# A change to a kernel

A Trainium2 kernel in raw Bass. Each change is traced through the code before it is run; then its result is given, and at the end why.

## The inputs

The reference program's inputs, by name, type and shape:

~~~text
x: float32 [3125, 32]
src: int32 [50000]
dst: int32 [50000]
edge_attr_3: float32 [50000, 3]
edge_weight: float32 [50000]
node_vec: float32 [3125]
L1_gnn_alpha1: float32 [1]
L1_gnn_alpha2: float32 [1]
L1_gnn_alpha3: float32 [1]
L1_gnn_alpha4: float32 [1]
L2_gnn_conv_w: float32 [3, 8, 32, 32]
L2_gnn_conv_b: float32 [3, 8, 32]
L2_gnn_wc: float32 [3, 3, 32]
L2_gnn_bg: float32 [3, 4, 32]
L3_gnn_stn1_w: float32 [125, 1, 64]
L3_gnn_stn1_b: float32 [64]
L3_gnn_stn2_w: float32 [125, 64, 64]
L3_gnn_stn2_b: float32 [64]
L3_gnn_stn3_w: float32 [64, 64]
L3_gnn_stn3_b: float32 [64]
L3_gnn_stn4_w: float32 [64, 3]
L3_gnn_stn4_b: float32 [3]
L3_gnn_conv_w: float32 [125, 32, 32]
L3_gnn_conv_b: float32 [32]
~~~

## The kernel

This version passes the check below. Parts that the changes do not touch are left out, as marked.

~~~python
from contextlib import ExitStack
import numpy as np
import concourse.bass as bass
from concourse import mybir
ALU = mybir.AluOpType
ACT = mybir.ActivationFunctionType
AX = mybir.AxisListType
F32 = mybir.dt.float32
F16 = mybir.dt.float16
BF16 = mybir.dt.bfloat16
I32 = mybir.dt.int32
P = 128
D = 32
SPLITS = 3
EPS = 1e-5
ITERS = 4
KS = 5
CELLS = KS - 1
NODE_ROWS = CELLS * CELLS * KS
def gnn_kernel(nc, x, src, dst, edge_attr, edge_weight, node_vec, alpha1, alpha2, alpha3, alpha4,
               conv_w, conv_b, wc, bg, stn1_w, stn1_b, stn2_w, stn2_b, stn3_w, stn3_b, stn4_w,
               stn4_b, sconv_w, sconv_b, out):
    N = x.shape[0]
    E = src.shape[0]
    LAYERS = conv_w.shape[0]
    H = stn2_w.shape[1]
    NP = 125
    NJ = N // NP
    assert NP * NJ == N and H == 2 * D
    U = 8
    B = U // 2
# ... lines 32 to 35 left out
    BANK = 512
    CHUNKS = [(c, min(BANK, N - c)) for c in range(0, N, BANK)]
    M = SPLITS * D + 1
    NOH = 4
    G = -(-(E + P * NJ) // (P * U)) * U
    GTURNS = G // U
# ... lines 42 to 48 stand in the diff
    ROUNDS = 1 + ITERS
# ... lines 50 to 55 stand in the diff
            return ctx.enter_context(nc.sbuf_tensor(name, shape, dt))
        def sem(name):
            return ctx.enter_context(nc.semaphore(name))
        tab_feat = nc.dram_tensor("tab_feat", (N, D), F32).ap()
        tab_t = nc.dram_tensor("tab_t", (N, 4), F32).ap()
        tab_z = [nc.dram_tensor(f"tab_z_{n}", (N * NODE_ROWS, 4 * c), F32).ap() for n, c in enumerate((H, D))]
        adj = nc.dram_tensor("adj", (NJ, NP, N), F32).ap()
        rows_dram = nc.dram_tensor("rows_dram", (P * G + T, PC), F32).ap()
        PS = ctx.enter_context(nc.psum_tensor("PS", [P, 8 * BANK], F32))
# ... lines 65 to 69 left out
        pay = sb("pay", [P, G, PC])
        basis = sb("basis", [P, G, 8])
        row2 = sb("row2", [P, 2, G], I32)
        dstg = sb("dstg", [P, G])
        block_of = sb("block_of", [1, G], I32)
        first_of = sb("first_of", [1, NJ + 1], I32)
        iota16 = sb("iota16", [P, N + 1], F16)
        iota_q = sb("iota_q", [P, NP])
# ... lines 78 to 81 left out
        fold = sb("fold", [M, D + 1])
# ... lines 83 to 89 stand in the diff
        oh = arena[:, 0:NOH * OHW].bitcast(BF16).rearrange("p (s n) -> p s n", s=NOH)
# ... lines 91 to 103 stand in the diff
        HC0 = HB0 + 2 * B * KS * KS
# ... lines 105 to 111 stand in the diff
        parts = sb("parts", [P, U, M + 1], BF16)
        pslot = sb("pslot", [P, 2, B, PC])
        slots = sb("slots", [P, 2, 2, B], I32)
# ... lines 115 to 118 left out
        accA = acc[0:NP, 0:N]
        pay0 = acc[:, 0:PC * T].rearrange("p (t c) -> p t c", c=PC)
        pos_i = sb("pos_i", [P, T], I32)
        xs, hs, cur = (sb(n, [NP, NJ, D]) for n in ("xs", "hs", "cur"))
# ... lines 123 to 141 stand in the diff
        gate_b = sb("gate_b", [NP, LAYERS, 3, D])
# ... lines 143 to 147 left out
        b1, b2, b3 = sb("b1", [NP, H]), sb("b2", [NP, H]), sb("b3", [NP, H])
        b4, bc = sb("b4", [NP, 3]), sb("bc", [NP, D])
        def tmp(width, at):
            return arena[0:NP, at:at + NJ * width].rearrange("p (j d) -> p j d", j=NJ)
        tmpA, tmpB = tmp(H, 0), tmp(H, NJ * H)
# ... lines 153 to 157 left out
        loaded_z = sem("loaded_z")
# ... lines 159 to 164 left out
        blocks_ready = sem("blocks_ready")
# ... lines 166 to 174 left out
        hat_sum = sem("hat_sum")
        gmsg_ready, gmsg_done = sem("gmsg_ready"), sem("gmsg_done")
# ... lines 177 to 180 left out
        gsum_done = sem("gsum_done")
# ... lines 182 to 186 left out
        table_built, table_stored = sem("table_built"), sem("table_stored")
        rows_ready = sem("rows_ready")
        edges_ready = sem("edges_ready")
        gathered = [sem(f"gathered{b}") for b in range(2)]
        raw_free = sem("raw_free")
        dve_loop = sem("dve_loop")
# ... lines 193 to 198 left out
        agg_copied = sem("agg_copied")
# ... lines 200 to 203 left out
        z_mm = sem("z_mm")
        z_dve, z_act = sem("z_dve"), sem("z_act")
        z_stored = [sem(f"z_stored{h}") for h in range(2)]
# ... lines 207 to 209 left out
        def gate(eng, name, s, value):
            eng.wait_ge(s, value)
# ... lines 212 to 219 stand in the diff
        n_rows = n_landed = n_raw = 0
        per_batch = {s: 16 * B * (2 if s[0] == "grouped" else 1) for s in GATHERS}
        for s in GATHERS:
            order[s], landed0[s], raw0[s] = n_rows, n_landed, n_raw
# ... lines 224 to 232 left out
        def _(sp):
            for h in range(2):
                sp.sem_inc(z_stored[h], 32)
            sp.sem_inc(a_stored, 32)
# ... lines 237 to 247 left out
            sp.dma_start(xs[:], node_rows(x)).then_inc(loaded, 16)
# ... lines 249 to 252 left out
            sp.dma_start(grouped_dram, pay[:].rearrange("p g c -> p (g c)")).then_inc(holes_stored, 16)
# ... lines 254 to 263 left out
            sp.dma_start(w4[:], stn4_w).then_inc(loaded_w, 16)
# ... lines 265 to 275 stand in the diff
                    for n in range(RING):
                        sp.wait_ge(a_used, k * NJ + RING * i + n + 1)
                        for p0, p1 in ((0, 112), (112, NP)):
# ... lines 279 to 303 stand in the diff
            sp.wait_ge(out_stored, 16)
# ... lines 305 to 366 left out
        def _(pe):
# ... lines 368 to 389 left out
            def transposes(view, width):
                n_tr[0] += 1
                pe.wait_ge(tr_ready, n_tr[0])
                for j in range(NJ):
                    c = BANK * (j // 4) + NP * (j % 4)
                    mm = pe.transpose(PS[0:width, c:c + NP], view[:, j, :], ident[0:NP, 0:NP])
                mm.then_inc(tr_done, 1)
            def products(lhs, rhs, cout, per_bank):
                n_mm[0] += 1
                pe.wait_ge(mm_ready, n_mm[0])
                for j in range(NJ):
                    c = BANK * (j // per_bank) + cout * (j % per_bank)
                    mm = pe.matmul(PS[0:NP, c:c + cout], lhs[:, NP * j:NP * j + NP], rhs,
                                   start=True, stop=True)
# ... lines 404 to 410 stand in the diff
                with pe.Fori(0, TURNS) as i:
                    for b in range(2):
                        pe.wait_ge(parts_ready, 2 * TURNS * k + 2 * i + b + 1)
                        for u in range(b * B, b * B + B):
                            pe.wait_ge(onehot_ready, t0 + U * i + u + 1)
                            for c, w in CHUNKS:
                                mm = pe.matmul(PS[0:M, c:c + w], parts[:, u, 0:M], oh[:, u % NOH, c:c + w],
                                               start=False, stop=False, skip_group_check=True)
                            mm.then_inc(tile_done, 1)
                for c, w in CHUNKS:
                    mm = pe.matmul(PS[0:M, c:c + w], zeros_l[:, 0:M], iota16[:, c:c + w], start=False, stop=True)
                mm.then_inc(sum_done, 1)
                pe.wait_ge(sum_copied, 2 * (ROUNDS + k + 1))
# ... lines 424 to 426 left out
                mm.then_inc(fold_done, 1)
            def adjacency():
                pe.sem_inc(ahot_used, 2)
                pe.wait_ge(blocks_ready, 1)
                pe.wait_ge(agg_copied, 1)
                with pe.Fori(0, NJ) as j:
# ... lines 433 to 437 left out
                    with pe.Fori(g0, g1) as g:
                        pe.wait_ge(ahot_ready, g + 1)
                        for c, w in CHUNKS:
                            mm = pe.matmul(PS[0:NP, c:c + w], srch2[:, bass.ds((g % 2) * P, NP)],
                                           oh2[:, bass.ds((g % 2) * 2 * OHW + c, w)],
                                           start=False, stop=True, skip_group_check=True)
                        mm.then_inc(ahot_used, 1)
# ... lines 445 to 451 stand in the diff
                        pe.wait_ge(a_loaded[n], 32 * (k * (NJ // RING) + i) + 32)
                        for m, c, w in DPARTS:
                            o = PS[D * (m % 4):D * (m % 4) + D, (m // 4) * BANK:(m // 4) * BANK + w]
# ... lines 455 to 461 stand in the diff
                    c = BANK * (j // 12) + 40 * (j % 12)
                    mm = pe.transpose(PS[0:NP, c:c + D], acc[0:D, j:N:NJ], ident[0:D, 0:D])
                mm.then_inc(fold_done, 1)
            def group_of(turn):
# ... lines 466 to 479 stand in the diff
                        pe.wait_ge(hat_ready, 2 * i + b + 1)
                        for u in range(B):
# ... lines 482 to 501 stand in the diff
                    c = (2 + 4 * (q % 2)) * BANK + u * P
                    mm = pe.transpose(PS[0:NP, c:c + P], grq[:, q % 2, u, :], ident[:, :])
                mm.then_inc(hot_turned, 1)
            def source_offsets(i, q):
                group = nc.values_load_multi_w_load_instructions(
                    block_of[0:1, bass.ds(B * i + B * q, B)], engines=(mybir.EngineType.PE,), min_val=0,
                    max_val=NJ - 1)[1]
                pe.wait_ge(hot_copied, i + q + 1)
                for u in range(B):
                    c = (3 + 4 * (q % 2)) * BANK + 4 * u
                    mm = pe.matmul(PS[:, c:c + 4], hotT[:, q % 2, u * P:(u + 1) * P],
                                   t4f[:, bass.ds(group[u] * 4, 4)], start=True, stop=True)
                mm.then_inc(tsrc_ready, 1)
            def build(n):
                width = (H, D)[n]
                pe.wait_ge(loaded_z, 16 * (n + 1))
                wz = wbuf if n == 0 else \
                    wbuf[0:D].rearrange("i k o -> i (k o)")[:, 0:KS ** 3 * D].rearrange("i (k o) -> i k o", o=D)
                per = BANK // width
                with pe.Fori(0, NJ) as j:
                    pe.wait_ge(z_in, NJ * n + j + 1)
                    for plane in range(KS):
                        if plane >= 1:
                            pe.wait_ge(z_dve, CELLS * (NJ * n + j) + max(plane - 1, 0) + 1)
                        if plane != 1:
                            pe.wait_ge(z_act, CELLS * (NJ * n + j) + max(plane - 2, 0) + 1)
                        for k0 in range(0, KS * KS, per):
                            k1 = min(k0 + per, KS * KS)
                            c = (plane % 2) * ZBANKS * BANK + k0 * width
                            mm = pe.matmul(PS[0:NP, c:c + (k1 - k0) * width], hcur[0:width, :],
                                           wz[0:width, plane * KS * KS + k0:plane * KS * KS + k1, :],
                                           start=True, stop=True)
                        mm.then_inc(z_mm, 1)
                        if n == 1 and plane >= 1:
                            source_offsets(SIDE * j, plane - 1)
                        if n == 1 and plane < SIDE:
                            turn_sources(SIDE * j, plane)
                if n == 1:
                    for q in range(SIDE * NJ, 2 * GTURNS):
                        turn_sources(0, q)
                        source_offsets(0, q)
            for stage in STAGES:
# ... lines 544 to 552 left out
                elif stage[0] == "hats":
                    hat_sums()
                    transposes(hsum[:, :, 0:KS ** 3], KS ** 3)
# ... lines 556 to 569 stand in the diff
        @block.scalar
        def _(act):
            n_ax = [0]
            def unary(pairs):
                n_ax[0] += 1
                act.wait_ge(ax_ready, n_ax[0])
                for out_, in_, f in pairs:
                    ins = nc.scalar.activation(out_, in_, f)
                ins.then_inc(ax_done, 1)
            def root(n):
                act.wait_ge(var_ready, n)
                nc.scalar.activation(st[:, 1, :], st[:, 0, :], ACT.Sqrt).then_inc(std_ready, 1)
            def set_rows(stage):
                if stage[0] == "pass":
                    rows = [src_i]
                else:
                    rows = [row2[:, 0, :], row2[:, 1, :]]
                with act.Fori(0, turns_of[stage]) as i:
                    for b in range(2):
                        gate(act, "act", raw_free, raw0[stage] + 2 * i + b + 1)
# ... lines 590 to 595 stand in the diff
            def offset_rows(i, q):
                gate(act, "act", raw_free, raw0[("offsets", 1)] + i + q + 1)
                nc.scalar.copy(slots[:, q % 2, 0, :],
                               row2[:, 0, bass.ds(B * i + B * q, B)]).then_inc(rows_ready, 1)
            def hot_back(i, q):
                act.wait_ge(hot_turned, i + q + 1)
                c = (2 + 4 * (q % 2)) * BANK
                nc.scalar.copy(hotT[:, q % 2], PS[0:NP, c:c + BANK]).then_inc(hot_copied, 1)
            def build(n):
                width = (H, D)[n]
                if n == 1:
                    offset_rows(0, 0)
                with act.Fori(0, NJ) as j:
                    for plane in range(1, KS):
                        if n == 1:
                            hot_back(SIDE * j, plane - 1)
                            offset_rows(SIDE * j, plane)
                        act.wait_ge(z_mm, KS * (NJ * n + j) + plane + 2)
                        act.wait_ge(z_dve, CELLS * (NJ * n + j) + plane + 1)
                        for d2 in range(2):
                            cp = nc.scalar.copy(*corner(plane, plane - 1, 1, d2, width))
                        cp.then_inc(z_act, 1)
                if n == 1:
                    for q in range(SIDE * NJ, 2 * GTURNS):
                        hot_back(0, q)
                        if q + 1 < 2 * GTURNS:
                            offset_rows(0, q + 1)
            act.sem_inc(z_act, 1)
            act.wait_ge(pay_ready, 1)
            def hand_edges(i, first):
                for b in range(2):
# ... lines 627 to 630 left out
                    nc.scalar.copy(slots[:, b, 0, :], pos_i[:, at]).then_inc(pslot_ready, 1)
# ... lines 632 to 636 left out
            act.wait_ge(edges_ready, 1)
            root(1)
            unary([(st[:, 7:9, :], st[:, 5:7, :], ACT.Sqrt)])
            for stage in STAGES:
                if stage[0] == "adj":
                    with act.Fori(0, NJ) as j:
                        act.wait_ge(a_sum, j + 1)
                        act.wait_ge(a_stored, 32 * j + 32)
# ... lines 645 to 654 stand in the diff
                    cp.then_inc(sum_copied, 1)
                    if k == 0:
                        root(2)
                    if k == ROUNDS - 1:
                        root(3)
                elif stage[0] == "pass":
                    k = stage[1]
                    set_rows(stage)
                    copy_sums(k)
                    unary([(g3[:, :, 0, :], g3[:, :, 0, :], ACT.Sigmoid), (g3[:, :, 1, :], g3[:, :, 1, :], ACT.Tanh)])
                    unary([(g3[:, :, 2, :], g3[:, :, 2, :], ACT.Sigmoid), (tmpA[:, :, 0:D], tmpB[:, :, 0:D], ACT.Tanh)])
                    if k == PASSES - 1:
                        root(4)
                elif stage[0] == "build":
                    build(0)
# ... lines 670 to 684 stand in the diff
            chain = [0]
            def link(ins):
                chain[0] += 1
                ins.then_inc(dve_chain, 1)
                dve.wait_ge(dve_chain, chain[0])
            def signal(s):
                dve.sem_inc(s, 1)
            TT = lambda o, a, b_, op: link(V.tensor_tensor(o, a, b_, op))
            TS = lambda o, a, s1, op0, s2=None, op1=None: link(
                V.tensor_scalar(o, a, s1, s2, op0, op1) if op1 is not None else V.tensor_scalar(o, a, s1, None, op0))
            CP = lambda o, a: link(V.tensor_copy(o, a))
            dve.sem_inc(dve_loop, 1)
            dve.sem_inc(hat_done, 2)
            dve.sem_inc(gmsg_done, 2)
            dve.sem_inc(z_dve, 1)
            dve.sem_inc(raw_free, 2)
# ... lines 701 to 798 left out
            with dve.Fori(0, TURNS) as i:
                for b in range(2):
                    at = bass.ds(U * i + b * B, B)
                    dve.wait_ge(qval_free, 2 * i + b + 1)
                    V.tensor_tensor(oneq[:, b], dst_q[:, at].unsqueeze(2).broadcast_to([P, B, NP]), qb, ALU.is_equal)
                    V.tensor_tensor(oner[:, b], dst_r[:, at].unsqueeze(2).broadcast_to([P, B, NJ]), rb,
                                    ALU.is_equal).then_inc(dve_loop, 1)
                    dve.wait_ge(dve_loop, 2 * NJ + 1 + 2 * i + b + 1)
                    V.tensor_tensor(qval[:, b], oner[:, b].unsqueeze(3).broadcast_to([P, B, NJ, 3]),
                                    val[:, at, :].unsqueeze(2).broadcast_to([P, B, NJ, 3]),
                                    ALU.mult).then_inc(qval_ready, 1)
# ... lines 810 to 816 stand in the diff
                TT(tB, tA, tA, ALU.mult)
                link(V.tensor_reduce(v, tB, AX.X, ALU.add))
                TS(v, v, 1.0 / D, ALU.mult, EPS, ALU.add)
# ... lines 820 to 824 left out
            def bcn(col, width=D):
                return col.unsqueeze(2).broadcast_to([NP, NJ, width])
            def adjacency():
                dve.sem_inc(a_copied, 2)
                signal(agg_copied)
                with dve.Fori(0, NJ) as j:
                    g0, g1 = nc.values_load_multi_w_load_instructions(
                        first_of[0:1, bass.ds(j, 2)], engines=(mybir.EngineType.DVE,), min_val=0, max_val=G)[1]
                    with dve.Fori(g0, g1) as g:
# ... lines 834 to 836 left out
                        V.tensor_scalar(oh2[:, bass.ds((g % 2) * 2 * OHW, N + 1)], iota16[:], dstg[:, bass.ds(g, 1)],
                                        None, ALU.is_equal).then_inc(ahot_ready, 1)
# ... lines 839 to 842 left out
            def dense_round(k):
# ... lines 844 to 849 stand in the diff
                cp.then_inc(sum_copied, 1)
# ... lines 851 to 855 left out
            DI, DW, DW2, RC, BI = 9, 10, 4, 11, 3
# ... lines 857 to 895 left out
            def transposed(width):
                signal(tr_ready)
                n_tr[0] += 1
                dve.wait_ge(tr_done, n_tr[0])
                CP(hT[0:width, 0:24 * NP].rearrange("c (a n) -> c a n", a=6),
                   PS[0:width, 0:6 * BANK].rearrange("c (a n) -> c a n", a=6)[:, :, 0:4 * NP])
                CP(hT[0:width, 24 * NP:25 * NP], PS[0:width, 6 * BANK:6 * BANK + NP])
            def product(to, cout, per_bank, bias):
                signal(mm_ready)
                n_mm[0] += 1
                dve.wait_ge(mm_done, n_mm[0])
                for a in range(0, NJ, per_bank):
                    n = min(per_bank, NJ - a)
                    c = BANK * (a // per_bank)
                    got = PS[0:NP, c:c + n * cout].rearrange("p (j d) -> p j d", d=cout)
                    if bias is None:
                        CP(to[:, a:a + n, :], got)
                    else:
                        TT(to[:, a:a + n, :], got, bias.unsqueeze(1).broadcast_to([NP, n, cout]), ALU.add)
            def bias_of(b_):
                return b_[:].unsqueeze(1).broadcast_to([NP, NJ, H])
# ... lines 917 to 920 left out
            def elu(v):
                TS(tmpA, v, 0.0, ALU.min)
                asked()
                TS(v, v, 0.0, ALU.max, -1.0, ALU.add)
                TT(v, v, tmpB, ALU.add)
# ... lines 926 to 936 left out
            def spline_basis(ps):
                pos, i0, one = knots(ps)
                q12 = arena[:, 9 * G:13 * G].rearrange("p (t q) -> p t q", q=4)
                rowf = arena[:, 13 * G:14 * G]
                side = (one, pos)
                for q in range(4):
                    TT(q12[:, :, q], side[q // 2][:, :, 0], side[q % 2][:, :, 1], ALU.mult)
                for g in range(2):
                    TT(basis[:, :, 4 * g:4 * g + 4], q12, side[g][:, :, 2:3].broadcast_to([P, G, 4]), ALU.mult)
                link(V.scalar_tensor_tensor(rowf, i0[:, :, 0], float(CELLS), i0[:, :, 1], ALU.mult, ALU.add))
                link(V.scalar_tensor_tensor(rowf, rowf, float(KS), i0[:, :, 2], ALU.mult, ALU.add))
                link(V.scalar_tensor_tensor(rowf, pay[:, :, 2], float(NODE_ROWS), rowf, ALU.mult, ALU.add))
                CP(row2[:, 0, :], rowf)
                TS(rowf, rowf, 1.0, ALU.add)
                CP(row2[:, 1, :], rowf)
            def hat_messages():
# ... lines 953 to 966 left out
                with dve.Fori(0, GTURNS) as i:
                    for b in range(2):
# ... lines 969 to 972 left out
                        V.tensor_tensor(hat12[:, b].rearrange("p u (k l) -> p u k l", k=KS),
                                        hats[:, 0, at, :].unsqueeze(3).broadcast_to([P, B, KS, KS]),
                                        hats[:, 1, at, :].unsqueeze(2).broadcast_to([P, B, KS, KS]),
                                        ALU.mult).then_inc(dve_loop, 1)
                        dve.wait_ge(dve_loop, base + 2 * i + b + 1)
# ... lines 978 to 981 left out
                loop0[0] = base + 2 * GTURNS
                dve.wait_ge(hat_sum, 1)
# ... lines 984 to 1013 stand in the diff
            def offsets(i, q):
                s = ("offsets", 1)
                b = q % 2
                us = slice(b * B, b * B + B)
                dve.wait_ge(tsrc_ready, i + q + 1)
                dve.wait_ge(gathered[b], landed0[s] + per_batch[s] // 2 * i + per_batch[s] * (q // 2 + 1))
                c = (3 + 4 * b) * BANK
                V.tensor_tensor(pay[:, bass.ds(B * i + B * q, B), 6:9], rawt[:, us, 0:3],
                                PS[:, c:c + 4 * B].rearrange("p (u c) -> p u c", c=4)[:, :, 0:3],
                                ALU.subtract).then_inc(raw_free, 1)
            def build(n):
                width = (H, D)[n]
                if n == 1:
                    source_onehots(0, 0)
                with dve.Fori(0, NJ) as j:
                    gate(dve, "dve", z_mm, KS * (NJ * n + j) + 1)
                    V.tensor_copy(hcur[0:width, :], hT[0:width, bass.ds(NP * j, NP)]).then_inc(z_in, 1)
                    for c1 in range(CELLS):
                        dve.wait_ge(z_mm, KS * (NJ * n + j) + c1 + 2)
                        if c1 >= 1:
                            dve.wait_ge(z_act, CELLS * (NJ * n + j) + c1 + 1)
                        dve.wait_ge(z_stored[c1 % 2], 32 * (2 * (NJ * n + j) + c1 // 2) + 32)
                        for d2 in range(2):
                            cp = V.tensor_copy(*corner(c1, c1, 0, d2, width))
                        cp.then_inc(z_dve, 1)
                        if n == 1:
                            source_onehots(SIDE * j, c1 + 1)
                            offsets(SIDE * j, c1)
                if n == 1:
                    for q in range(SIDE * NJ, 2 * GTURNS):
                        if q + 1 < 2 * GTURNS:
                            source_onehots(0, q + 1)
                        offsets(0, q)
                for h in range(2):
                    dve.wait_ge(z_stored[h], 32 + 32 * 2 * NJ * (n + 1))
# ... lines 1049 to 1065 left out
                TT(gate_b[:, :, g, :], cb[:, :, m, :], cb[:, :, m + 1, :], ALU.add)
                TT(gate_b[:, :, g, :], gate_b[:, :, g, :], gbg[:, :, own, :], ALU.add)
# ... lines 1068 to 1073 stand in the diff
            TT(xs[:], xs[:], cur[:], ALU.add)
            layernorm(2)
            CP(cur[:], hs[:])
            for r in range(ITERS):
                dense_round(1 + r)
                TS(cur[:], agg[:, :, 0:D], alphas[0:NP, 0:1], ALU.mult)
# ... lines 1080 to 1085 stand in the diff
                TT(cur[:], cur[:], bcn(st[:, DW, :]), ALU.mult)
                signal(table_built)
# ... lines 1088 to 1095 left out
                TT(g3[:, :, 2, :], g3[:, :, 2, :], tmpB[:, :, 0:D], ALU.add)
                CP(tmpB[:, :, 0:D], cur[:])
                asked()
# ... lines 1099 to 1127 stand in the diff
            build(1)
            dve.wait_ge(raw_free, 2 + raw0[("offsets", 1)] + 2 * GTURNS)
            TT(pay[:, :, 3:6], pay[:, :, 3:6], pay[:, :, 6:9], ALU.add)
# ... lines 1131 to 1137 stand in the diff
            signal(out_ready)
# ... lines 1139 to 1155 left out
~~~

## The check

Each version is built for the chip and then run in the instruction-level simulator with its race detector on. The run must end, and the outputs must be finite and agree with the reference within bounds. A version can fail by a data race, a semaphore race, a deadlock, NaN or inf, wrong values, a read of memory that it has not written, or a refusal by the build. The simulator fills memory that was never written with NaN and refuses most reads of bytes that still belong to an earlier tile. The race detector takes semaphore waits and drains, with what follows from them, as order. Queue order serves between TensorE's matmuls and transposes, except in the row-tile case below; on another engine it does not order a compute instruction's write after an earlier compute instruction's read, whatever the distance. It also counts as data races, when nothing orders them, two engines on one PSUM bank and 32-partition quadrant, reads included; two matmuls from different row tiles of one tiling mode into one bank and quadrant; and two Pool instructions in which different Q7 cores both read or both write the same 16 partitions, the cores being counted from each operand's start partition. A wait on an engine's compute instruction covers its earlier compute instructions. Most reads of SBUF or PSUM bytes last written under another tensor's name are refused, padding included.

## Change 1, to the kernel above

~~~diff
--- before.py
+++ after.py
@@ -42,7 +42,6 @@
     PC = 9
     ZROWS = CELLS * KS
     ZS = ZROWS * 4 * H
-    SIDE = CELLS
     ZBANKS = 4
     KP1 = KS ** 3 + 1
     PASSES = LAYERS
@@ -50,6 +49,10 @@
     RING = 5
     DB = 448
     DPARTS = [(n, c, min(DB, N - c)) for n, c in enumerate(range(0, N, DB))]
+    SIDE = RING - 1
+    SLOTS = NJ // RING * SIDE
+    assert SIDE == CELLS and SIDE % 2 == 0 and 2 * GTURNS >= 2 + ROUNDS * SLOTS and GTURNS * 2 >= NJ * SIDE
+    GSUM0 = 4
     ctx = ExitStack()
     with ctx:
         def sb(name, shape, dt=F32):
@@ -83,7 +86,9 @@
         zeros_l = sb("zeros_l", [P, P], BF16)
         zeros_f = sb("zeros_f", [P, P])
         alphas = sb("alphas", [P, 4])
-        arena = sb("arena", [P, 2 * ZS])
+        arena = sb("arena", [P, max(2 * ZS, U * 8 * H + 2 * N)])
+        wb = sb("wb", [P, KS ** 3 * H])
+        hT = sb("hT", [P, NJ * NP])
         OHW = (N + 2) // 2
         oh2 = arena[:, 0:2 * OHW].bitcast(BF16)
         srch2 = arena[:, NOH * OHW:NOH * OHW + P].bitcast(BF16)
@@ -91,13 +96,12 @@
         RAW0 = NOH * OHW
         rawf = arena[:, RAW0:RAW0 + U * D].rearrange("p (u r) -> p u r", u=U)
         raw = arena[:, 0:U * 8 * H].rearrange("p (u r) -> p u r", u=U)
-        grq = arena[:, U * 8 * H:U * 8 * H + 2 * B * NP].rearrange("p (b u q) -> p b u q", b=2, u=B)
-        GM0 = U * 8 * H + 2 * B * NP
-        gmsg = arena[:, GM0:GM0 + 2 * B * H].rearrange("p (b u f) -> p b u f", b=2, u=B)
+        grq = wb[:, 2 * N:2 * N + 2 * B * NP].rearrange("p (b u q) -> p b u q", b=2, u=B)
+        gmsg = wb[:, 2 * N + 2 * B * NP:2 * N + 2 * B * (NP + H)].rearrange("p (b u f) -> p b u f", b=2, u=B)
         FREE0 = ZROWS * 4 * D
         rawt = arena[:, FREE0:FREE0 + U * 4].rearrange("p (u r) -> p u r", u=U)
         hotT = arena[0:NP, FREE0 + U * 4:FREE0 + U * 4 + 2 * BANK].rearrange("p (b n) -> p b n", b=2)
-        assert FREE0 + U * 4 + 2 * BANK <= U * 8 * H and GM0 <= ZS
+        assert FREE0 + U * 4 + 2 * BANK <= ZS
         hats = arena[:, 9 * G:24 * G].rearrange("p (c g k) -> p c g k", c=3, k=KS)
         HB0 = 0
         hat12 = arena[:, HB0:HB0 + 2 * B * KS * KS].rearrange("p (b u k) -> p b u k", b=2, u=B)
@@ -105,7 +109,7 @@
         hat123 = arena[:, HC0:HC0 + 2 * B * KP1].rearrange("p (b u k) -> p b u k", b=2, u=B)
         HQ0 = HC0 + 2 * B * KP1
         hatq = arena[:, HQ0:HQ0 + 2 * B * NP].rearrange("p (b u q) -> p b u q", b=2, u=B)
-        zs = arena[:, :].rearrange("p (h c) -> p h c", h=2)
+        zs = arena[:, 0:2 * ZS].rearrange("p (h c) -> p h c", h=2)
         oneq = arena[:, 0:2 * B * NP].rearrange("p (b u q) -> p b u q", b=2, u=B)
         oner = arena[:, 1000:1000 + 2 * B * NJ].rearrange("p (b u r) -> p b u r", b=2, u=B)
         qval = arena[:, 1200:1200 + 2 * B * NJ * 3].rearrange("p (b u r v) -> p b u r v", b=2, u=B, v=3)
@@ -123,19 +127,18 @@
         agg = sb("agg", [NP, NJ, D + 1])
         lcur = sb("lcur", [NP, RING, D])
         h64 = sb("h64", [NP, NJ, H])
-        hT = sb("hT", [P, NJ * NP])
         hcur = sb("hcur", [H, NP])
         scal = sb("scal", [NP, NJ, 3])
         nvec = sb("nvec", [NP, NJ])
         st = sb("st", [NP, 12, NJ])
         t4 = sb("t4", [NP, NJ, 4])
         t4f = t4[:].rearrange("p j c -> p (j c)")
-        wb = sb("wb", [P, KS ** 3 * H])
         wbuf = wb[0:H, :].rearrange("i (k o) -> i k o", o=H)
         hot_g = arena[:, 6 * T:6 * T + NJ * T // 2].bitcast(F16)
         run_g = wb[:, 0:NJ * T // 2].bitcast(F16)
         attr0 = wb[:, NJ * T // 2:NJ * T // 2 + 3 * T].rearrange("p (t c) -> p t c", c=3)
-        ring = [arena[0:NP, n * N:(n + 1) * N] for n in range(3)] + [wb[0:NP, n * N:(n + 1) * N] for n in range(2)]
+        ring = [arena[0:NP, U * 8 * H + n * N:U * 8 * H + (n + 1) * N] for n in range(2)] + \
+            [wb[0:NP, n * N:(n + 1) * N] for n in range(2)] + [hT[0:NP, 0:N]]
         st128 = sb("st128", [P, 6, NJ])
         hsum = arena[0:NP, 0:NJ * KP1].rearrange("p (j k) -> p j k", k=KP1)
         gate_w = sb("gate_w", [D, LAYERS, 3, D])
@@ -212,8 +215,8 @@
             eng.sem_inc(gate_pass[name], 1)
         def node_rows(ap):
             return ap.rearrange("(p j) d -> p j d", p=NP)
-        STAGES = [("adj", 0)] + [("dense", k) for k in range(ROUNDS)] + [("pass", k) for k in range(PASSES)]
-        STAGES += [("hats", 0), ("build", 0), ("grouped", 0), ("offsets", 1), ("grouped", 1)]
+        STAGES = [("adj", 0), ("hats", 0), ("build", 0)] + [("dense", k) for k in range(ROUNDS)] + [("grouped", 0)]
+        STAGES += [("pass", k) for k in range(PASSES)] + [("offsets", 1), ("grouped", 1)]
         GATHERS = [s for s in STAGES if s[0] in ("pass", "offsets", "grouped")]
         turns_of = {s: TURNS if s[0] == "pass" else GTURNS for s in GATHERS}
         order, landed0, raw0 = {}, {}, {}
@@ -265,11 +268,23 @@
             for b in range(2):
                 sp.wait_ge(scattered[b], 16 * B * TURNS)
             sp.dma_start(pay[:].rearrange("p g c -> p (g c)"), grouped_dram).then_inc(pay_loaded, 16)
+            sp.wait_ge(blocks_ready, 1)
+            sp.dma_start(wbuf[:], stn2_w.rearrange("k i o -> i k o")).then_inc(loaded_z, 16)
             with sp.Fori(0, NJ) as j:
                 sp.wait_ge(a_copied, 2 * j + 4)
                 for p0, p1 in ((0, 112), (112, NP)):
                     sp.dma_start(adj[bass.ds(j, 1), p0:p1].squeeze(0), accA[p0:p1]).then_inc(a_stored, 16)
+            def store_table(n, width):
+                zt = tab_z[n].rearrange("(p j c r) f -> j c p (r f)", p=NP, j=NJ, c=CELLS)
+                with sp.Fori(0, NJ) as j:
+                    for c1 in range(CELLS):
+                        sp.wait_ge(z_act, CELLS * (NJ * n + j) + c1 + 2)
+                        for p0, p1 in ((0, 112), (112, NP)):
+                            sp.dma_start(zt[bass.ds(j, 1), c1, p0:p1].squeeze(0),
+                                         zs[p0:p1, c1 % 2, 0:ZROWS * 4 * width]).then_inc(z_stored[c1 % 2], 16)
+            store_table(0, H)
             sp.wait_ge(a_stored, 32 * NJ + 32)
+            sp.wait_ge(edges_ready, 2)
             sp.sem_inc(a_used, RING)
             for k in range(ROUNDS):
                 with sp.Fori(0, NJ // RING) as i:
@@ -279,25 +294,14 @@
                             sp.dma_start(ring[n][p0:p1], adj[bass.ds(RING * i + n, 1), p0:p1].squeeze(0)
                                          ).then_inc(a_loaded[n], 16)
             sp.wait_ge(a_used, RING + NJ * ROUNDS)
-            sp.dma_start(wbuf[:], stn2_w.rearrange("k i o -> i k o")).then_inc(loaded_z, 16)
-            for k in range(PASSES):
-                sp.wait_ge(table_built, k + 1)
-                sp.dma_start(node_rows(tab_feat), cur[:]).then_inc(table_stored, 16)
-            def store_table(n, width):
-                zt = tab_z[n].rearrange("(p j c r) f -> j c p (r f)", p=NP, j=NJ, c=CELLS)
-                with sp.Fori(0, NJ) as j:
-                    for c1 in range(CELLS):
-                        sp.wait_ge(z_act, CELLS * (NJ * n + j) + c1 + 2)
-                        for p0, p1 in ((0, 112), (112, NP)):
-                            sp.dma_start(zt[bass.ds(j, 1), c1, p0:p1].squeeze(0),
-                                         zs[p0:p1, c1 % 2, 0:ZROWS * 4 * width]).then_inc(z_stored[c1 % 2], 16)
-            store_table(0, H)
-            sp.wait_ge(z_mm, KS * NJ + 1)
             sp.dma_start(wbuf[0:D].rearrange("i k o -> i (k o)")[:, 0:KS ** 3 * D]
                          .rearrange("i (k o) -> i k o", o=D),
                          sconv_w.rearrange("k i o -> i k o")).then_inc(loaded_z, 16)
-            sp.wait_ge(table_built, PASSES + 1)
+            sp.wait_ge(table_built, 1)
             sp.dma_start(node_rows(tab_t), t4[:]).then_inc(t_stored, 16)
+            for k in range(PASSES):
+                sp.wait_ge(table_built, k + 2)
+                sp.dma_start(node_rows(tab_feat), cur[:]).then_inc(table_stored, 16)
             store_table(1, D)
             sp.wait_ge(out_ready, 1)
             sp.dma_start(node_rows(out), xs[:]).then_inc(out_stored, 16)
@@ -404,7 +408,7 @@
                 mm.then_inc(mm_done, 1)
             def edge_pass(k):
                 t0 = k * T
-                pe.wait_ge(agg_copied, 2 + ROUNDS + k)
+                pe.wait_ge(agg_copied, 4 + ROUNDS + k)
                 for c, w in CHUNKS:
                     pe.matmul(PS[0:M, c:c + w], zeros_l[:, 0:M], iota16[:, c:c + w], start=True, stop=False)
                 s = ("pass", k)
@@ -445,7 +449,7 @@
                     pe.matmul(PS[0:1, 7 * BANK:7 * BANK + 1], zeros_l[:, 0:1], iota16[:, 0:1], start=True,
                               stop=True).then_inc(a_sum, 1)
             def dense_round(k):
-                pe.wait_ge(agg_copied, 2 + k)
+                pe.wait_ge(agg_copied, 4 + k)
                 with pe.Fori(0, NJ // RING) as i:
                     pe.wait_ge(lcur_ready, k * (NJ // RING) + i + 1)
                     for n in range(RING):
@@ -455,7 +459,9 @@
                             mm = pe.matmul(o, lcur[:, n, :], ring[n][:, c:c + w], start=False, stop=True,
                                            skip_group_check=True)
                         mm.then_inc(a_used, 1)
-                pe.matmul(PS[0:1, 7 * BANK:7 * BANK + 1], zeros_l[:, 0:1], iota16[:, 0:1], start=True,
+                        if n < SIDE:
+                            grouped_batch(SIDE * i + k * SLOTS, n)
+                pe.matmul(PS[0:1, 3 * BANK:3 * BANK + 1], zeros_l[:, 0:1], iota16[:, 0:1], start=True,
                           stop=True).then_inc(dense_done, 1)
                 pe.wait_ge(sum_copied, 2 * (k + 1))
                 for j in range(NJ):
@@ -466,14 +472,14 @@
                 return nc.values_load_multi_w_load_instructions(
                     block_of[0:1, bass.ds(U * turn, U)], engines=(mybir.EngineType.PE,), min_val=0,
                     max_val=NJ - 1)[1]
-            def zero_banks(first, last):
-                for c in range(0, 7 * BANK, BANK):
+            def zero_banks(b0, b1, first, last):
+                for c in range(b0 * BANK, b1 * BANK, BANK):
                     mm = pe.matmul(PS[0:NP, c:c + BANK], zeros_l[:, 0:NP], iota16[:, 0:BANK], start=first, stop=last)
                 return mm
             def hat_sums():
                 pe.wait_ge(blocks_ready, 1)
-                pe.wait_ge(agg_copied, 2 + ROUNDS + PASSES)
-                zero_banks(True, False)
+                pe.wait_ge(agg_copied, 2)
+                zero_banks(0, 7, True, False)
                 with pe.Fori(0, GTURNS) as i:
                     group = group_of(i)
                     for b in range(2):
@@ -482,20 +488,32 @@
                             mm = pe.matmul(PS[0:NP, bass.ds(group[b * B + u] * P, KP1)], hatq[:, b, u, :],
                                            hat123[:, b, u, :], start=False, stop=False, skip_group_check=True)
                         mm.then_inc(hat_done, 1)
-                zero_banks(False, True).then_inc(hat_sum, 1)
-            def grouped_pass(n):
-                width = (H, D)[n]
-                pe.wait_ge(agg_copied, 3 + ROUNDS + PASSES + n)
-                zero_banks(True, False)
+                zero_banks(0, 7, False, True).then_inc(hat_sum, 1)
+            def grouped_batch(i, q):
+                group = nc.values_load_multi_w_load_instructions(
+                    block_of[0:1, bass.ds(B * i + B * q, B)], engines=(mybir.EngineType.PE,), min_val=0,
+                    max_val=NJ - 1)[1]
+                pe.wait_ge(gmsg_ready, i + q + 1)
+                for u in range(B):
+                    mm = pe.matmul(PS[0:NP, bass.ds(group[u] * H + GSUM0 * BANK, H)], grq[:, q % 2, u, :],
+                                   gmsg[:, q % 2, u, :], start=False, stop=False, skip_group_check=True)
+                mm.then_inc(gmsg_done, 1)
+            def grouped_rest():
+                for q in range(ROUNDS * SLOTS, 2 * GTURNS):
+                    grouped_batch(0, q)
+                zero_banks(GSUM0, 8, False, True).then_inc(gsum_done, 1)
+            def grouped_last():
+                pe.wait_ge(agg_copied, 4 + ROUNDS + PASSES)
+                zero_banks(0, 2, True, False)
                 with pe.Fori(0, GTURNS) as i:
                     group = group_of(i)
                     for b in range(2):
-                        pe.wait_ge(gmsg_ready, 2 * (GTURNS * n + i) + b + 1)
+                        pe.wait_ge(gmsg_ready, 2 * (GTURNS + i) + b + 1)
                         for u in range(B):
-                            mm = pe.matmul(PS[0:NP, bass.ds(group[b * B + u] * width, width)], grq[:, b, u, :],
-                                           gmsg[:, b, u, 0:width], start=False, stop=False, skip_group_check=True)
+                            mm = pe.matmul(PS[0:NP, bass.ds(group[b * B + u] * D, D)], grq[:, b, u, :],
+                                           gmsg[:, b, u, 0:D], start=False, stop=False, skip_group_check=True)
                         mm.then_inc(gmsg_done, 1)
-                zero_banks(False, True).then_inc(gsum_done, 1)
+                zero_banks(0, 2, False, True).then_inc(gsum_done, 1)
             def turn_sources(i, q):
                 pe.wait_ge(hot_ready, i + q + 1)
                 for u in range(B):
@@ -556,14 +574,18 @@
                     products(hT[0:KS ** 3], w1[:, :], H, 8)
                     transposes(h64, H)
                 elif stage[0] == "grouped":
-                    grouped_pass(stage[1])
-                    if stage[1] == 0:
+                    if stage[1] == 1:
+                        grouped_last()
+                    else:
+                        grouped_rest()
                         transposes(h64, H)
                         products(hT[0:H], w3[:, :], H, 8)
                         transposes(h64, H)
                         products(hT[0:H], w4[:, :], 3, 25)
                 elif stage[0] == "build":
                     build(0)
+                    pe.wait_ge(agg_copied, 3)
+                    zero_banks(GSUM0, 8, True, False)
                 elif stage[0] == "offsets":
                     transposes(hs, D)
                     build(1)
@@ -590,6 +612,11 @@
                         for g, r in enumerate(rows):
                             cp = nc.scalar.copy(slots[:, b, g, :], r[:, bass.ds(U * i + b * B, B)])
                         cp.then_inc(rows_ready, 1)
+            def grouped_rows(i, q):
+                gate(act, "act", raw_free, raw0[("grouped", 0)] + i + q + 1)
+                at = bass.ds(B * i + B * q, B)
+                nc.scalar.copy(slots[:, q % 2, 0, :], row2[:, 0, at])
+                nc.scalar.copy(slots[:, q % 2, 1, :], row2[:, 1, at]).then_inc(rows_ready, 1)
             def copy_sums(k):
                 act.wait_ge(sum_done, k + 1)
                 nc.scalar.copy(accS[:, 1536:N], PS[0:M, 1536:N]).then_inc(sum_copied, 1)
@@ -645,10 +672,16 @@
                         nc.scalar.copy(accA[:, 3 * BANK:N], PS[0:NP, 3 * BANK:N]).then_inc(a_copied, 1)
                 elif stage[0] == "dense":
                     k = stage[1]
+                    if k == 0:
+                        act.wait_ge(edges_ready, 2)
+                        grouped_rows(0, 0)
+                        grouped_rows(0, 1)
                     act.wait_ge(dense_in, k + 1)
                     with act.Fori(0, NJ // RING) as i:
                         gate(act, "act", a_used, k * NJ + RING * i + RING)
                         nc.scalar.copy(lcur[:], cur[:, bass.ds(RING * i, RING), :]).then_inc(lcur_ready, 1)
+                        for q in range(2, 2 + SIDE):
+                            grouped_rows(SIDE * i + k * SLOTS, q)
                     act.wait_ge(dense_done, k + 1)
                     for m, c, w in DPARTS[4:]:
                         cp = nc.scalar.copy(acc[0:D, c:c + w], PS[D * (m % 4):D * (m % 4) + D, BANK:BANK + w])
@@ -670,15 +703,16 @@
                 elif stage[0] == "offsets":
                     act.wait_ge(edges_ready, 3)
                     build(1)
-                else:
-                    if stage[0] != "hats":
-                        act.wait_ge(edges_ready, {("grouped", 0): 2, ("grouped", 1): 4}[stage])
-                        set_rows(stage)
-                    if stage == ("hats", 0):
-                        unary([(tmpB, tmpA, ACT.Exp)])
-                    if stage == ("grouped", 0):
-                        unary([(tmpB, tmpA, ACT.Exp)])
-                        unary([(tmpB, tmpA, ACT.Exp)])
+                elif stage == ("hats", 0):
+                    unary([(tmpB, tmpA, ACT.Exp)])
+                elif stage == ("grouped", 0):
+                    for q in range(ROUNDS * SLOTS + 2, 2 * GTURNS):
+                        grouped_rows(0, q)
+                    unary([(tmpB, tmpA, ACT.Exp)])
+                    unary([(tmpB, tmpA, ACT.Exp)])
+                elif stage == ("grouped", 1):
+                    act.wait_ge(edges_ready, 4)
+                    set_rows(stage)
         @block.vector
         def _(dve):
             V = nc.vector
@@ -810,7 +844,8 @@
             loop0 = [2 * NJ + 1 + 2 * TURNS]
             def layernorm(n):
                 m, v = st[:, 2, :], st[:, 0, :]
-                tA, tB = (hT[0:NP, n * NJ * D:(n + 1) * NJ * D].rearrange("p (j d) -> p j d", j=NJ) for n in range(2))
+                tA, tB = (h64[:].rearrange("p j f -> p (j f)")[:, h * NJ * D:(h + 1) * NJ * D]
+                          .rearrange("p (j d) -> p j d", j=NJ) for h in range(2))
                 link(V.tensor_reduce(m, xs[:], AX.X, ALU.add))
                 TS(m, m, -1.0 / D, ALU.mult)
                 TT(tA, xs[:], m.unsqueeze(2).broadcast_to([NP, NJ, D]), ALU.add)
@@ -844,6 +879,9 @@
                 link(V.memset(PS[:, 0:2 * BANK], 0.0))
                 signal(agg_copied)
                 signal(dense_in)
+                with dve.Fori(0, NJ // RING) as i:
+                    for q in range(SIDE):
+                        grouped_batch(SIDE * i + k * SLOTS, q)
                 dve.wait_ge(dense_done, k + 1)
                 for m, c, w in DPARTS[:4]:
                     cp = V.tensor_copy(acc[0:D, c:c + w], PS[D * m:D * m + D, 0:w])
@@ -984,30 +1022,34 @@
                 CP(hsum[:, 0:24, :].rearrange("p (a j) d -> p a j d", a=6),
                    PS[0:NP, 0:6 * BANK].rearrange("p (a j d) -> p a j d", a=6, j=4)[:, :, :, 0:KP1])
                 CP(hsum[:, 24, :], PS[0:NP, 6 * BANK:6 * BANK + KP1])
-            def grouped_pass(n):
+            def grouped_step(n, m, at, b, landed):
                 width = (H, D)[n]
-                s = ("grouped", n)
+                us = slice(b * B, b * B + B)
+                dve.wait_ge(gmsg_done, m + 2 * GTURNS * n + 1)
+                V.tensor_tensor(grq[:, b], pay[:, at, 0:1].broadcast_to([P, B, NP]),
+                                iota_q[:].unsqueeze(1).broadcast_to([P, B, NP]), ALU.is_equal)
+                dve.wait_ge(gathered[b], landed)
+                rr = raw[:, us, 0:8 * width].rearrange("p u (c f) -> p u c f", f=width)
+                V.tensor_tensor(rr, rr, basis[:, at, :].unsqueeze(3).broadcast_to([P, B, 8, width]),
+                                ALU.mult).then_inc(dve_loop, 1)
+                dve.wait_ge(dve_loop, m + gbase[n] + 1)
+                V.tensor_reduce(gmsg[:, b, :, 0:width],
+                                raw[:, us, 0:8 * width].rearrange("p u (c f) -> p u f c", f=width), AX.X,
+                                ALU.add).then_inc(raw_free, 1)
+                dve.wait_ge(raw_free, m + 2 + raw0[("grouped", n)] + 1)
+                dve.sem_inc(gmsg_ready, 1)
+            def grouped_batch(i, q):
+                s = ("grouped", 0)
+                grouped_step(0, i + q, bass.ds(B * i + B * q, B), q % 2,
+                             per_batch[s] // 2 * i + landed0[s] + per_batch[s] * (q // 2 + 1))
+            def grouped_last():
+                s = ("grouped", 1)
                 signal(agg_copied)
-                base = loop0[0]
                 with dve.Fori(0, GTURNS) as i:
                     for b in range(2):
-                        at = bass.ds(U * i + b * B, B)
-                        us = slice(b * B, b * B + B)
-                        dve.wait_ge(gmsg_done, 2 * (GTURNS * n + i) + b + 1)
-                        V.tensor_tensor(grq[:, b], pay[:, at, 0:1].broadcast_to([P, B, NP]),
-                                        iota_q[:].unsqueeze(1).broadcast_to([P, B, NP]), ALU.is_equal)
-                        dve.wait_ge(gathered[b], landed0[s] + per_batch[s] * i + per_batch[s])
-                        rr = raw[:, us, 0:8 * width].rearrange("p u (c f) -> p u c f", f=width)
-                        V.tensor_tensor(rr, rr, basis[:, at, :].unsqueeze(3).broadcast_to([P, B, 8, width]),
-                                        ALU.mult).then_inc(dve_loop, 1)
-                        dve.wait_ge(dve_loop, base + 2 * i + b + 1)
-                        V.tensor_reduce(gmsg[:, b, :, 0:width],
-                                        raw[:, us, 0:8 * width].rearrange("p u (c f) -> p u f c", f=width), AX.X,
-                                        ALU.add).then_inc(raw_free, 1)
-                        dve.wait_ge(raw_free, 2 + raw0[s] + 2 * i + b + 1)
-                        dve.sem_inc(gmsg_ready, 1)
-                loop0[0] = base + 2 * GTURNS
-                dve.wait_ge(gsum_done, n + 1)
+                        grouped_step(1, 2 * i + b, bass.ds(U * i + b * B, B), b,
+                                     landed0[s] + per_batch[s] * i + per_batch[s])
+                dve.wait_ge(gsum_done, 2)
             def source_onehots(i, q):
                 V.tensor_tensor(grq[:, q % 2], pay[:, bass.ds(B * i + B * q, B), 0:1].broadcast_to([P, B, NP]),
                                 iota_q[:].unsqueeze(1).broadcast_to([P, B, NP]), ALU.is_equal).then_inc(hot_ready, 1)
@@ -1068,6 +1110,20 @@
             dve.wait_ge(pay_loaded, 16)
             TS(dstg[:], pay[:, :, 2], -float(MID), ALU.add)
             adjacency()
+            hat_messages()
+            TS(st[:, RC, :], hsum[:, :, KS ** 3], 1.0, ALU.max)
+            link(V.reciprocal(st[:, RC, :], st[:, RC, :]))
+            transposed(KS ** 3)
+            product(h64, H, 8, None)
+            TT(h64[:], h64[:], bcn(st[:, RC, :], H), ALU.mult)
+            TT(h64[:], h64[:], bias_of(b1), ALU.add)
+            elu(h64[:])
+            transposed(H)
+            build(0)
+            spline_basis(pay[:, :, 3:6])
+            signal(edges_ready)
+            gbase = [loop0[0], None]
+            signal(agg_copied)
             TT(cur[:], hs[:], bcn(st[:, DI, :]), ALU.mult)
             dense_round(0)
             TT(cur[:], agg[:, :, 0:D], bcn(st[:, DI, :]), ALU.mult)
@@ -1080,6 +1136,20 @@
                 TT(cur[:], cur[:], bcn(st[:, BI, :]), ALU.add)
                 TS(cur[:], cur[:], 0.0, ALU.max)
             TT(xs[:], xs[:], cur[:], ALU.add)
+            for q in range(ROUNDS * SLOTS, 2 * GTURNS):
+                grouped_batch(0, q)
+            loop0[0] = gbase[0] + 2 * GTURNS
+            dve.wait_ge(gsum_done, 1)
+            TT(h64[:], PS[0:NP, GSUM0 * BANK:GSUM0 * BANK + NJ * H].rearrange("p (j f) -> p j f", f=H), bcn(st[:, RC, :], H), ALU.mult)
+            TT(h64[:], h64[:], bias_of(b2), ALU.add)
+            elu(h64[:])
+            transposed(H)
+            product(h64, H, 8, b3[:])
+            elu(h64[:])
+            transposed(H)
+            product(t4[:, :, 0:3], 3, 25, b4[:])
+            link(V.memset(t4[:, :, 3:4], 0.0))
+            signal(table_built)
             layernorm(3)
             CP(cur[:], hs[:])
             for l in range(LAYERS):
@@ -1099,29 +1169,6 @@
                 TT(cur[:], g3[:, :, 2, :], tmpA[:, :, 0:D], ALU.mult)
             TT(xs[:], xs[:], cur[:], ALU.add)
             layernorm(4)
-            hat_messages()
-            TS(st[:, RC, :], hsum[:, :, KS ** 3], 1.0, ALU.max)
-            link(V.reciprocal(st[:, RC, :], st[:, RC, :]))
-            transposed(KS ** 3)
-            product(h64, H, 8, None)
-            TT(h64[:], h64[:], bcn(st[:, RC, :], H), ALU.mult)
-            TT(h64[:], h64[:], bias_of(b1), ALU.add)
-            elu(h64[:])
-            transposed(H)
-            build(0)
-            spline_basis(pay[:, :, 3:6])
-            signal(edges_ready)
-            grouped_pass(0)
-            TT(h64[:], PS[0:NP, 0:NJ * H].rearrange("p (j f) -> p j f", f=H), bcn(st[:, RC, :], H), ALU.mult)
-            TT(h64[:], h64[:], bias_of(b2), ALU.add)
-            elu(h64[:])
-            transposed(H)
-            product(h64, H, 8, b3[:])
-            elu(h64[:])
-            transposed(H)
-            product(t4[:, :, 0:3], 3, 25, b4[:])
-            link(V.memset(t4[:, :, 3:4], 0.0))
-            signal(table_built)
             CP(row2[:, 0, :], pay[:, :, 2])
             signal(edges_ready)
             transposed(D)
@@ -1131,7 +1178,8 @@
             TS(pay[:, :, 3:6], pay[:, :, 3:6], 0.0, ALU.max, 1.0, ALU.min)
             spline_basis(pay[:, :, 3:6])
             signal(edges_ready)
-            grouped_pass(1)
+            gbase[1] = loop0[0]
+            grouped_last()
             TT(cur[:], PS[0:NP, 0:NJ * D].rearrange("p (j f) -> p j f", f=D), bcn(st[:, RC, :]), ALU.mult)
             TT(cur[:], cur[:], bc[:].unsqueeze(1).broadcast_to([NP, NJ, D]), ALU.add)
             TT(xs[:], xs[:], cur[:], ALU.add)
~~~

### Trace

1. Hunks in order.
 - Constants: SIDE = RING - 1, SLOTS, an assert, GSUM0 = 4.
 - Buffers: arena grows; wb and hT move up; grq and gmsg move to wb; ring becomes two arena slices, two wb slices and hT.
 - STAGES: hats and build 0 before dense, grouped 0 before the passes.
 - SP: stn2_w load early, store_table(0) before the rounds, new wait on edges_ready 2, table_built renumbered.
 - PE: agg_copied numbers, grouped_batch inside dense_round, dummy matmul to bank 3, group sums in banks 4 to 7.
 - ACT: grouped_rows inside dense; hats and grouped branches rewritten.
 - DVE: layernorm scratch to h64, grouped_step, grouped_batch in dense_round, main sequence reordered.

2. Sizes. `hT[0:width, 24 * NP:25 * NP]` gives NJ = 25, so N = 3125 and H = 64. ZS = 20*4*64 = 5120. The arena is max(10240, 4096 + 6250) = 10346 words, 106 more than before. Its ring slices span 4096..10346, clear of raw at 0..4096. In wb (8000 words) the ring takes 0..6250, grq 6250..7250 and gmsg 7250..7762. hT is exactly 3125 wide. The layernorm halves in h64 are 2 * 800 = 1600 words, all of it. These fit without overlap.

3. Do the group sums share a bank with dense work? Sums take 25*64 = 1600 columns from bank 4, so banks 4 to 7. DPARTS has 7 parts in banks 0 and 1, the fold transposes reach bank 2 (j = 24), and the dummy with `start=True` now sits in bank 3. It would have cleared written bits in bank 7, but no longer does. `zero_banks(GSUM0, 8, True, False)` sets the bits first, after agg_copied 3; DVE's build ends by waiting for both z_stored counts, which follow the z_act copies. Disjoint and ordered.

4. agg_copied numbers. adjacency makes 1, hat_messages 2, the new signal 3, dense k makes 4 + k, pass k makes 9 + k, grouped_last 9 + PASSES. The PE waits are 1, 2, 3, 4 + k, 4 + ROUNDS + k and 4 + ROUNDS + PASSES, equal in each case. One side question: do PE's hat zeros over banks 3 to 6 follow ACT's last adjacency copy of those banks? DVE's lines at the end of adjacency and the start of hat_messages are left out, so this stays unproved either way.

5. Batch counts inside a round. Batch m in DVE waits gmsg_done m + 1, which starts at 2, so batch m - 2 is finished before grq slot m % 2 is rewritten. Gathers: per_batch = 16*4*2 = 128. For m = 0 the wait is landed0 + 128; for k = 2, i = 1, q = 3 the base is 44 and the wait is 64*44 + 128*2 = 3072 = 128*24, right for m = 47. raw_free after batch m is m + 3 from raw0 = 0, and the wait `m + 2 + raw0 + 1` matches.

6. Does the interleaving of one round move? ACT sets batches 0 and 1 first, then in iteration i sets 4i + 20k + 2 to 4i + 20k + 5. The last, at i = 0, k = 0, is batch 5: raw_free 6, so DVE batch 3, so PE batch 1. PE batch 1 needs lcur_ready 1, given before ACT sets those rows, and ring loads that SP starts after edges_ready 2. The last iteration, k = 4, i = 4, sets rows up to 16 + 80 + 5 = 101. It moves, and ACT leaves round 4 with rows 0 to 101 set.

7. SP order. The sconv_w load covers wb columns 0..4000 and waits a_used RING + 125, so ring reads have ended; grq and gmsg sit above 6250. table_built 1 releases the t4 store, then k + 2 releases each feature table. DVE signals t4 first, then the passes. The order agrees.

8. ScalarE between the rounds and grouped. The reordered DVE sequence must meet the ACT sequence in order. The printed, unchanged end of ACT's dense branch is:
`if k == 0: root(2)` and `if k == ROUNDS - 1: root(3)`,
with root(n) doing `act.wait_ge(var_ready, n)` before its Sqrt. The Trainium skill says the ScalarE queue is strict FIFO, and this wait stands in ACT's own stream, so nothing later on ACT passes it. Who brings var_ready to 3?

9. The calls of layernorm on DVE are numbered like the roots: layernorm(2) follows dense_round(0), and layernorm(3) pairs with root(3). Its increment line is left out, but the pairing is fixed by root(n) waiting for n and the calls layernorm(2), (3), (4) matching root(2), (3), (4). Before the change layernorm(3) stood directly after `TT(xs[:], xs[:], cur[:], ALU.add)`. Now there stand between them:
 - `for q in range(ROUNDS * SLOTS, 2 * GTURNS): grouped_batch(0, q)`
 - `dve.wait_ge(gsum_done, 1)`
 - `elu(h64[:])`, a transposed and a product, a second `elu(h64[:])`
 - the t4 product and signal(table_built).

10. Following both engines after round 4. ACT: copies its sums, increments sum_copied to 10, enters root(3), waits var_ready >= 3 with the value at 2. DVE: finishes dense_round(4) and starts batch 100. Rows 100 and 101 were set (step 6), so both can complete. Batch 102, if it exists, waits on `gathered[0]` for rows that ACT would set only in `for q in range(ROUNDS * SLOTS + 2, 2 * GTURNS): grouped_rows(0, q)`, in the ("grouped", 0) branch after root(3). DVE stops there.

11. Does the smallest permitted GTURNS avoid it? With 2 * GTURNS = 102, PE's grouped_rest closes the sums and gsum_done is 1. DVE then reaches elu: `TS(tmpA, v, 0.0, ALU.min)`, `asked()`, then it reads tmpB, the output of `unary([(tmpB, tmpA, ACT.Exp)])`. That unary is also in ACT's grouped branch, behind root(3). DVE cannot have its exponent, ACT cannot have its variance. The cycle closes for every size.

12. Could root(3) be met by another count? root(1) and root(2) used 1 and 2, and root(4) still waits for 4 after the last pass, so an extra early increment has no place in the printed numbering. hat_messages and build(0) come before root(2) and contain no layernorm in print.

13. Weighing. Buffers, banks and batch counters agree; the unproved bank order of step 4 is only possible. The cycle of steps 8 to 11 needs no particular timing: ACT waits at root(3) for DVE's layernorm(3), and DVE waits for ACT's grouped rows or Exp. The forecast is that the run stops after the last dense round with both engines waiting.

Verdict before the run: it deadlocks (chance of passing: 3 in 100).

### Result

The version deadlocked.

~~~text
DeadlockException: Deadlock detected!
simulate(): machine quiescent with 8 timeline(s) still parked — deadlock:
  Core 0: ACT waits for DVE, DVE waits for PL, PL waits for ACT.
  The program has branches, so an instruction said to be still to come may never run.
  Core 0: ACT is stuck at I-5997 (Activation, kernel.py:603): var_ready (Sem141) is 2 and must be >= 3. DVE I-7832 (EventSemaphore, just before kernel.py:857) would add 1, but comes 38 instructions after I-7757, where DVE is stuck; 1 more instruction would add to it.
  Core 0: DVE is stuck at I-7757 (TensorTensor, kernel.py:1033): gathered0 (Sem147) is 6528 and must be >= 6656. PL I-743 (DMACopy, kernel.py:364) adds 16 on each pass of its loop, and PL is stuck in that loop at I-740; 31 more instructions would add to it.
  Core 0: PL is stuck at I-740 (EventSemaphore, just before kernel.py:364): rows_ready (Sem145) is 102 and must be >= 103. ACT I-6001 (TensorCopy, kernel.py:619) would add 1, but comes 3 instructions after I-5997, where ACT is stuck; 17 more instructions would add to it.
  Core 0: PE is stuck at I-9113 (FusedRegOps, just before kernel.py:498): gmsg_ready (Sem130) is 102 and must be >= 103. DVE I-7761 (EventSemaphore, just before kernel.py:1029) would add 1, but comes 2 instructions after I-7757, where DVE is stuck; 3 more instructions would add to it.
  ... the rest is left out
~~~

## Trying a fix

Steps 8 to 11 found this: var_ready stays at 2 under root(3), rows_ready at 102, and gathered0 at 6528 where batch 102 needs 128 * 52 = 6656. ACT must serve the remaining rows and both Exp calls before root(3), matching DVE's new order.

~~~diff
--- before.py
+++ after.py
@@ -689,6 +689,4 @@
                     if k == 0:
                         root(2)
-                    if k == ROUNDS - 1:
-                        root(3)
                 elif stage[0] == "pass":
                     k = stage[1]
@@ -711,4 +709,5 @@
                     unary([(tmpB, tmpA, ACT.Exp)])
                     unary([(tmpB, tmpA, ACT.Exp)])
+                    root(3)
                 elif stage == ("grouped", 1):
                     act.wait_ge(edges_ready, 4)
~~~

ACT now sets the rows from 102 on, runs the two Exp calls, and only then waits for var_ready 3, the order in which DVE asks. No count changes, and root(3) still precedes pass 0; root(2) and root(4) already match. The remaining risk is a race or wrong value in the reordered passes and second build, which the first run never reached. The printed buffers and counts agree there, so a pass is likely. Chance of passing: 77 in 100.

The patched version passed the check.

The pass confirms the new place of `root(3)`; the patched version was not run on a chip. The patch cures the fault and keeps the reordering: DVE calls `layernorm(3)` after `signal(table_built)` anyway, so no printed overlap is lost. With DVE's new order kept, ACT must serve the remaining rows first, as the try says; a mend on the other engine, which was not run, would return `layernorm(3)` to its place before the remaining `grouped_batch` calls on DVE. The printed places of `root(2)` and `root(4)` need no mending.

## Why change 1 failed

The deciding rule comes from the code: each engine executes its own waits in program order, so a wait must not stand ahead of work that its own release needs. Before the change, `layernorm(3)` followed the last round directly on DVE, and that order protected `root(3)` in ACT's dense branch. A chip would hang too (not run): the Trainium skill's page on debugging hangs names an unsatisfiable set of semaphore waits as a usual cause.

The trace in hindsight. Steps 8 to 10 decided it, and they hold. The trace did not name the Pool engine's part in the ring, though step 10's wait on `gathered[0]` implies it. Step 9 rested on a left-out increment line; the message confirms that a later DVE instruction would add the missing one. Step 4's open question on the PSUM banks rested on left-out lines; the patched version, which keeps those lines, shows no race in the simulator. Step 11's case of exactly 102 batches did not arise, since a batch 102 exists.

To carry over. When a block of work moves ahead of another on one engine, list every wait the other engines keep for the displaced result, and check that nothing the moved block needs stands behind such a wait in their own order.
